# A change to a kernel

A Trainium2 kernel in raw Bass. Each change is traced through the code before it is run; then its result is given, and at the end why.

## The inputs

From the reference program:

~~~python
kernel_name = 'mk_prb_d2_jaxref_r8_1ea637'
~~~

The reference program's inputs, by name, type and shape:

~~~text
L0_attn_input_tensor: float32 [8, 512, 128]
L0_attn_in_proj_w: float32 [512, 128]
L0_attn_conv_w: float32 [256, 4]
L0_attn_conv_b: float32 [256]
L0_attn_x_proj_w: float32 [40, 256]
L0_attn_dt_proj_w: float32 [256, 8]
L0_attn_dt_proj_b: float32 [256]
L0_attn_A_log: float32 [256, 16]
L0_attn_D_skip: float32 [256]
L0_attn_out_proj_w: float32 [128, 256]
L0_attn_ln0_g: float32 [128]
L0_attn_ln0_b: float32 [128]
L0_attn_q_w: float32 [128, 128]
L0_attn_q_b: float32 [128]
L0_attn_k_w: float32 [128, 128]
L0_attn_k_b: float32 [128]
L0_attn_w_g: float32 [128, 1]
L0_attn_proj_w: float32 [128, 128]
L0_attn_proj_b: float32 [128]
L0_attn_fl_w: float32 [128, 128]
L0_attn_fl_b: float32 [128]
L0_attn_lni_g: float32 [128]
L0_attn_lni_b: float32 [128]
L0_attn_ln1_g: float32 [128]
L0_attn_ln1_b: float32 [128]
L0_attn_d1_w: float32 [512, 128]
L0_attn_d1_b: float32 [512]
L0_attn_d2_w: float32 [128, 512]
L0_attn_d2_b: float32 [128]
L0_attn_ln2_g: float32 [128]
L0_attn_ln2_b: float32 [128]
L0_ffn_W1: float32 [8, 128, 512]
L0_ffn_b1: float32 [8, 512]
L0_ffn_W2: float32 [8, 512, 128]
L0_ffn_b2: float32 [8, 128]
L0_ffn_Wr: float32 [128, 8]
L0_ffn_br: float32 [8]
L0_ffn_gamma: float32 [128]
L0_ffn_beta: float32 [128]
L1_attn_wq: float32 [1024, 128]
L1_attn_bq: float32 [1024]
L1_attn_wk: float32 [1024, 128]
L1_attn_bk: float32 [1024]
L1_attn_wv: float32 [1024, 128]
L1_attn_bv: float32 [1024]
L1_attn_wo: float32 [128, 1024]
L1_attn_bo: float32 [128]
L1_ffn_Wg: float32 [128, 8]
L1_ffn_bg: float32 [8]
L1_ffn_W1: float32 [8, 128, 512]
L1_ffn_W2: float32 [8, 512, 128]
L1_ffn_W3: float32 [8, 128, 512]
~~~

## The kernel

This version passes the check below. Parts that the changes do not touch are left out, as marked.

~~~python
from contextlib import ExitStack
import numpy as np
import concourse.bass as bass
from concourse import mybir
ALU = mybir.AluOpType
ACT = mybir.ActivationFunctionType
AX = mybir.AxisListType
F32 = mybir.dt.float32
BF16 = mybir.dt.bfloat16
U32 = mybir.dt.uint32
I32 = mybir.dt.int32
B, S, D = 8, 512, 128
# ... lines 13 to 16 left out
STATES = 16
# ... lines 18 to 20 left out
HEADS, DK = 16, 64
# ... lines 22 to 51 left out
        self.sem, self.per, self.unit, self.lead = ctx.enter_context(nc.semaphore(name)), per, unit, lead
    def at(self, b, k=None):
        k = self.per if k is None else k
        return b * (self.per * self.unit) + (self.lead * self.per + k) * self.unit
# ... lines 56 to 59 left out
        self.whole, self.sem, self.base, self.per = signal, signal.sem, base, per
    def at(self, b, k=None):
        return self.whole.at(b, self.base + (self.per if k is None else k))
# ... lines 63 to 74 left out
def build(nc, xT, weights, vecs, conv_rows, dt_w, a_log, moe, experts,
          row_biases, cos, sin, identity, causal, row_of, in_u_w, outT):
    ctx = ExitStack()
    with ctx:
# ... lines 79 to 199 left out
        scan_d = signal("scan_d", STATES)
# ... lines 201 to 283 left out
        ys_d = signal("ys_d")
        yt_mm = signal("yt_mm")
        out_d = signal("out_d")
        n1 = Norm(ctx, nc, "norm_x", X[:, :], x_in, 1e-5, xn, FT[:, :], stats[:, 0, :, 0:TILES])
        n0 = Norm(ctx, nc, "norm_0", M0, m0_d, 1e-12, CX, CSQ, stats[:, 1, :, 0:TILES])
        ni = Norm(ctx, nc, "norm_i", H, h_d, 1e-12, CX, CSQ, None)
        n_1 = Norm(ctx, nc, "norm_1", M1, m1_d, 1e-12, CX, CSQ, stats[:, 2, :, 0:TILES])
        n_2 = Norm(ctx, nc, "norm_2", M2, m2_d, 1e-12, CX, CSQ, stats[:, 3, :, 0:TILES])
        nf = Norm(ctx, nc, "norm_f", YF, yf_d, 1e-5, CX, CSQ, stats[:, 4, :, 0:TILES])
        nx = Norm(ctx, nc, "norm_x2", X2[:, :], x2_d, 1e-5, CX, CSQ, stats[:, 5, :, 0:TILES])
        qk_stats = stats[:, 6, :, :]
        g_stats = stats[:, 7, :, 0:1]
        norms = (n1, n0, ni, n_1, n_2, nf, nx)
        by_pe = [u_mm, r_mm, dt_mm, bc_mm, dp_mm, b_mm, c_mm, m_mm, q_mm, k_mm, qk_ss_mm, qs_mm, ks_mm, is_mm, qw_mm, proj_mm, fl_mm,
                 d1_mm, d2_mm, lg_mm, wb_mm, e1_mm, e2_mm, v_mm, pj_mm, sc_mm, pt_mm, pv_mm, ot_mm, wo_mm, gl_mm,
                 xtok_mm, rank_mm, xt_mm, gg_mm, ug_mm, dn_mm, yt_mm] + [n.by_pe for n in norms]
        by_act = [biased, u_silu, r_silu, soft, da_exp, qsq_d, ksq_d, q_gelu, g_act, d1_gelu, rt_act,
                  e1_gelu, v_copy, p_exp, pt_copy, ot_copy, gt_act, sl_act, xtok_c, xt_copy, yo_copy] + [n.s_square for n in norms]
        by_dve = [qk_root, kn_d, qp_d, kp_d, xn_done, dt_copy, bc_split, relu_d, delta_d, wide_d, db_mul, scan_d, hc_mul, m0_d, h_d, qn_d, gu_d,
                  gk_d, lni_d, hsm_d, m1_d, h2_d, m2_d, l0a_d, xm_d, rt_d, wb_d, yf_d, l0f_d, x2_d, xn2_d, rot_d,
                  nm_d, rec_d, o_d, x3_d, gt_d, pick_d, place_d, kept_d, sx_d, hh_d, out_d] + [n.by_dve for n in norms]
        by_pool = [du_d, skip_y, y_add, y_gate, xnb_d, rope_d, xw_d, ys_d]
        by_sp = [x_in, xb_in, *ew_in, out_st, idx_rd, swap_in, tile_rd, *mw_in, xg_in, *yo_st]
        F_STEPS = 29
        X_AFTER = {0: 1, 1: 2, 2: 3, 6: 4, 7: 5, 8: 6, 10: 7, 11: 8, 15: 9, 16: 10, 18: 11}
        TOKEN_PARTS = [("gate", 0), ("up", 0)]
        for i_ in range(1, MOE_TILES):
            TOKEN_PARTS += [("gate", i_), ("up", i_), ("down", i_ - 1)]
        TOKEN_PARTS.append(("down", MOE_TILES - 1))
        PARTS_AFTER = (0,1,2,1,2,1,2,1,2,1,2,1,2,2,2,1,2,1,2,1,1,1,1,2,2,1,2,1,2,1)
        assert len(PARTS_AFTER) == F_STEPS + 1 and sum(PARTS_AFTER) == len(TOKEN_PARTS) - 2
        EARLY = 2
        EARLY_AT = {23: ((0, 0),), 24: ((0, 1),), 25: ((0, 2), (1, 0)), 26: ((1, 1),), 27: ((1, 2),)}
        PHASE_1 = [("o", 0), ("x", 0), ("t", TOKEN_PARTS[0]), ("t", TOKEN_PARTS[1]), ("f", -1)]
        PHASE_1 += [("t", u) for u in TOKEN_PARTS[2:2 + PARTS_AFTER[0]]]
        part_ = 2 + PARTS_AFTER[0]
        for p in range(F_STEPS):
            PHASE_1.append(("f", p))
            PHASE_1 += [("t", u) for u in TOKEN_PARTS[part_:part_ + PARTS_AFTER[p + 1]]]
            part_ += PARTS_AFTER[p + 1]
            if p in X_AFTER:
                PHASE_1.append(("x", X_AFTER[p]))
            PHASE_1 += [("s", piece) for piece in EARLY_AT.get(p, ())]
        F_USES = {}
        for key, of, bank, read in (
                ("mean_x", "f", FM, (n1.s_centred, 1)), ("mamba", "b", FC, (m0_d, 1)),
                ("mean_0", "b", FB, (n0.s_centred, 1)),
                ("var_x", "f", FM, (n1.s_root, 1)), ("var_0", "b", FC, (rt_d, 1)),
                ("spread_x", "f", FM, (xn_done, 1)), ("spread_0", "b", FB, (h_d, 1)),
                ("u0", "f", FM, (u_silu, 1)), ("q", "b", FC, (qp_d, 1)), ("k", "b", FB, (kp_d, 1)),
                ("mean_i", "b", FM, (ni.s_centred, 1)), ("ss", "b", FM, (qk_root, 2)),
                ("spread_q", "b", FC, (qn_d, 1)), ("spread_k", "b", FB, (kn_d, 1)), ("spread_i", "b", FM, (lni_d, 1)),
                ("qw", "b", FC, (g_act, 1)), ("wb", "b", FB, (wb_d, 1)), ("u1", "f", FM, (u_silu, 2)),
                ("proj", "b", FB, (hsm_d, 1)), ("r0", "f", FM, (r_silu, 1)), ("fl", "b", FC, (m1_d, 1)),
                ("r1", "f", FM, (r_silu, 2)), ("mean_1", "b", FB, (n_1.s_centred, 1)),
                ("var_1", "b", FC, (n_1.s_root, 1)), ("bc", "f", FM, (bc_split, 2)), ("spread_1", "b", FB, (h2_d, 1)),
                ("dt", "f", FM, (dt_copy, 1)), ("d1_0", "b", FB, (d1_gelu, 1)), ("d1_1", "b", FC, (d1_gelu, 2)),
                ("d1_2", "b", FB, (d1_gelu, 3)), ("d1_3", "b", FC, (d1_gelu, 4)), ("d2", "b", FM, (m2_d, 1)),
                ("mean_2", "b", FB, (n_2.s_centred, 1)), ("dp0", "f", FM, (relu_d, 1)), ("var_2", "b", FC, (n_2.s_root, 1)),
                ("dp1", "f", FM, (relu_d, 2)),
                ("spread_2", "b", FB, (l0a_d, 1)),
                ("up0", "b", FC, (e1_gelu, 1)), ("up1", "b", FB, (e1_gelu, 2)), ("up2", "b", FC, (e1_gelu, 3)),
                ("up3", "b", FB, (e1_gelu, 4)), ("down0", "b", FM, (yf_d, 4)), ("up4", "b", FC, (e1_gelu, 5)),
                ("up5", "b", FB, (e1_gelu, 6)), ("up6", "b", FC, (e1_gelu, 7)), ("up7", "b", FB, (e1_gelu, 8)),
                ("down1", "b", FM, (yf_d, 5)), ("mean_f", "b", FB, (nf.s_centred, 1)), ("var_f", "b", FB, (nf.s_root, 1)),
                ("spread_f", "b", FB, (l0f_d, 1)), ("mean_n", "b", FB, (nx.s_centred, 1)),
                ("var_n", "b", FB, (nx.s_root, 1)), ("spread_n", "b", FB, (xn2_d, 1))):
            F_USES[key] = (of, bank, read)
        F_BANK = {key: bank for key, (of, bank, read) in F_USES.items()}
        n1.key, n0.key, ni.key, n_1.key, n_2.key, nf.key, nx.key = "x0i12fn"
        def read_before(key, of):
            keys = list(F_USES)
            for k in reversed(keys[:keys.index(key)]):
                if F_USES[k][0] in of and F_USES[k][1] is F_USES[key][1]:
                    return F_USES[k][0], F_USES[k][2]
            return None
        N_TILES = HEADS * TILES
        PER_PAIR = 2 * TILES
        STEPS = N_TILES // 2
        RING = [G[1], G[0], FM, G[4]]
# ... lines 364 to 371 stand in the diff
        for n_ in range(FIRST, STATES):
            at_ = (n_ - FIRST) * STEPS / (STATES - FIRST)
            for part_ in range(3):
                PIECES[int(at_ + (0.0, 0.7, 1.45)[part_])].append((n_, part_))
        PICKS_AT = {s_: [] for s_ in range(STEPS)}
        for n_ in range(FIRST, STATES):
            d_ = next(s_ for s_ in PIECES if (n_, 0) in PIECES[s_])
            h_ = next(s_ for s_ in PIECES if (n_, 2) in PIECES[s_])
            PICKS_AT[d_].append((n_, 0))
            PICKS_AT[max(d_ + 1, h_ - 1)].append((n_, 1))
        def tile_of(n):
            return n % 2, n // 2 % TILES
        def column(n):
            h, t = tile_of(n)
            return h * TILES + t
        MISC = FC
        guest = {}
        for s_ in range(STEPS):
            j_, t_ = s_ // TILES, s_ % TILES
            if s_ < 2:
                guest[s_] = (("proj", 2 + s_), (biased, 3 + s_))
            if t_ in PROJECT_AT and j_ + 2 < PAIRS:
                m_ = 2 * (j_ + 2) + PROJECT_AT.index(t_)
                guest[s_] = (("proj", m_), (biased, m_ + 1))
            if t_ == OUT_STEP and j_:
                guest[s_] = (("out", j_ - 1), (ot_copy, j_))
            if s_ == RETURN_STEP:
                guest[s_] = (("return", 0), (out_d, 0))
            if s_ in TURN_STEPS and s_ not in guest:
                g_ = TURN_STEPS.index(s_)
                guest[s_] = (("turn", g_), (xt_copy, g_ + 1))
        ring_bank, ring_free = {}, {}
        for n_ in range(N_TILES):
            ring_bank["score", n_] = RING[n_ % 4]
            ring_free["score", n_] = [(p_exp, n_ - 3)] if n_ >= 4 else [[(biased, 1)], [], [], [(biased, 2)]][n_]
        freed_ = []
        for s_, (key, freed) in guest.items():
            ring_bank[key], ring_free[key], freed_ = MISC, freed_, [freed]
        ring_bank["out", PAIRS - 1], ring_free["out", PAIRS - 1] = MISC, freed_
        for m_ in range(2):
            ring_bank["proj", m_], ring_free["proj", m_] = RING[(0, 3)[m_]], []
        assert len(set(k for k, _ in guest.values())) == len(guest)
        assert all(("turn", g_) in ring_bank for g_ in range(TURNS)) and all(("proj", m_) in ring_bank for m_ in range(2 * PAIRS))
        def ot_slot(j):
            if j < 4:
                return EW[:, :, :].rearrange("p k c -> p (k c)")[:, j * S:(j + 1) * S]
            if j < 7:
                return MW[:, SLOTS - 1, (j - 4) * S:(j - 3) * S]
            return OT
        block = ctx.enter_context(nc.Block())
        def laps(eng, front, phase_1, phase_2, late=None, finish=None):
            front(0)
            phase_1(0, None, 1)
            if late is not None:
                late()
            phase_2(0, 1, None)
            with eng.Fori(1, B - 1) as b:
                phase_1(b, b - 1, b + 1)
                phase_2(b, b + 1, b - 1)
            phase_1(B - 1, B - 2, None)
            phase_2(B - 1, None, B - 2)
            phase_1(None, B - 1, None)
            if finish is not None:
                finish(B - 1)
        def each_step(b, t, f, filter_step, token_use, front_start, attention_end, early_scan):
            for kind, k in PHASE_1:
                if kind == "f" and b is not None:
                    filter_step(b, k, f)
                if kind == "t" and t is not None:
                    token_use(t, k[0], k[1], b)
                if kind == "o" and t is not None:
                    attention_end(t, b)
                if kind == "x" and f is not None:
                    front_start(f, k, b)
                if kind == "s" and f is not None:
                    early_scan(f, k[0], k[1], b)
        @block.sync
        def _(sp):
            for s in by_sp:
                s.head_start(sp)
# ... lines 452 to 525 left out
            def phase_2(b, f, t):
                for m in range(2 * PAIRS):
                    swap_pairs(b, m)
                    if t is not None and m == STORE_AFTER:
                        store_out(t)
                    if m == ROWS_AFTER:
# ... lines 532 to 541 left out
        def _(pe):
# ... lines 543 to 627 left out
            def main_b(b, n, filtered):
                if n == EARLY:
# ... lines 630 to 737 left out
            def token_use(b, part, i, following):
                if part == "gate":
                    gate_rows(b, i)
                elif part == "up":
# ... lines 742 to 791 left out
            def values_in(b, f):
                for n in range(2 * TILES):
                    if n >= len(V_BANK):
                        pe.wait_ge(v_copy.sem, v_copy.at(b, n + 1 - len(V_BANK)))
                    elif n == 2 and f is not None:
                        pe.wait_ge(db_mul.sem, db_mul.at(f, EARLY))
# ... lines 798 to 865 left out
            def early_scan(f, n, part, b):
                if part == 0:
                    front_b(f, n, b, FM)
                elif part == 1:
# ... lines 870 to 877 left out
            def phase_2(b, f, t):
# ... lines 879 to 882 left out
                if f is not None:
                    main_b(f, EARLY, b)
                values_in(b, f)
                rows_out(b)
                if f is not None:
                    main_c(f, EARLY)
# ... lines 889 to 894 left out
                for s in range(STEPS):
                    j, t_ = s // TILES, s % TILES
                    key = guest[s][0] if s in guest else (None, None)
# ... lines 898 to 900 left out
                    if f is not None:
                        for n, part in PICKS_AT[s]:
                            if part == 0:
# ... lines 904 to 907 left out
                    if s == 0 and f is not None:
                        pe.wait_ge(hc_mul.sem, hc_mul.at(f, EARLY))
# ... lines 910 to 919 left out
                    if t_ == 0 and s + 2 < STEPS:
                        scores(b, s + 2)
                    weigh_values(b, 2 * s)
                    if t_ and s + 2 < STEPS:
                        scores(b, s + 2)
                weigh_values(b, N_TILES - 1)
# ... lines 926 to 941 left out
        def _(act):
# ... lines 943 to 950 left out
            def front_start(f, p, b):
# ... lines 952 to 964 left out
                elif p in (9, 10):
                    h = p - 9
                    if h == 0:
                        act.wait_ge(scan_d.sem, scan_d.at(f - 1))
# ... lines 969 to 976 left out
            def front_step(b, n, halves=(0, 1)):
                if n == 0 and halves[0] == 0:
                    act.wait_ge(delta_d.sem, delta_d.at(b))
                if n >= 2 and halves[0] == 0:
                    act.wait_ge(scan_d.sem, scan_d.at(b, n - 1))
# ... lines 982 to 1035 left out
            def token_use(b, part, i, following):
                if part == "down":
                    rows_done(b, i)
                if part != "gate":
# ... lines 1040 to 1062 left out
            def exponentials(b, n, f):
# ... lines 1064 to 1068 left out
                if n == 0 and f is not None:
                    act.wait_ge(y_add.sem, y_add.at(f, EARLY))
# ... lines 1071 to 1088 left out
            def early_scan(f, n, part, b):
                if part == 0:
# ... lines 1091 to 1093 left out
            def phase_2(b, f, t):
                if f is not None:
                    front_step(f, EARLY)
# ... lines 1097 to 1104 left out
                for s in range(STEPS):
                    copy_turned(b, 2 * s)
                    key = guest[s][0] if s in guest else (None, None)
                    if s + 1 < STEPS:
                        exponentials(b, 2 * s + 2, f)
                    if f is not None:
                        for n, part in PIECES[s]:
                            if part == 0:
                                front_step(f, n, (0,))
                    copy_turned(b, 2 * s + 1)
                    if f is not None:
                        for n, part in PIECES[s]:
                            if part == 0:
                                front_step(f, n, (1,))
                    if s + 1 < STEPS:
# ... lines 1120 to 1134 left out
        def _(dve):
# ... lines 1136 to 1230 left out
            def front_step(b, n, part, b_bank=FB, c_bank=FB, early=False):
                if part == 0:
# ... lines 1233 to 1236 left out
                elif part == 1:
                    dve.wait_ge(db_mul.sem, db_mul.at(b, n + 1))
                    dve.wait_ge(da_exp.sem, da_exp.at(b, 2 * n + 2))
                    dve.tensor_tensor_scan(HS[:, :, :].rearrange("p h s -> p (h s)"), DA[:, n % 2, :, :].rearrange("p h s -> p (h s)"),
                                           D1[:, :, :].rearrange("p h s -> p (h s)"), 0.0, ALU.mult, ALU.add).then_inc(scan_d.sem, 1)
                else:
                    dve.wait_ge(scan_d.sem, scan_d.at(b, n + 1))
# ... lines 1244 to 1250 left out
                    else:
# ... lines 1252 to 1256 left out
                        if n in (0, EARLY):
                            dve.wait_ge(dn_mm.sem, dn_mm.at(b - 2))
                    dve.tensor_tensor(hc, HS[:, :, :], c_bank[:, :].unsqueeze(1).to_broadcast([P, HALVES, S]), ALU.mult).then_inc(hc_mul.sem, 1)
            def early_scan(f, n, part, b):
                front_step(f, n, part, FM, FC, True)
# ... lines 1262 to 1381 left out
            def token_use(b, part, i, following):
                if part != "up":
# ... lines 1384 to 1512 left out
            def phase_2(b, f, t):
                rotate(b, 0)
                gate_logits(b)
                if f is not None:
                    front_step(f, EARLY, 0)
                rotate(b, 1)
                gate_top(b)
                if f is not None:
                    front_step(f, EARLY, 1)
# ... lines 1522 to 1524 left out
                if f is not None:
                    front_step(f, EARLY, 2)
                for s in range(STEPS):
                    j, t_ = s // TILES, s % TILES
                    key = guest[s][0] if s in guest else (None, None)
                    if s + 1 < STEPS:
# ... lines 1531 to 1542 left out
                    if f is not None:
                        for n, part in PIECES[s]:
                            front_step(f, n, part)
# ... lines 1546 to 1550 left out
            def front(b):
                for p in range(12):
                    front_start(b, p, None)
                for n in range(STATES):
                    for part in range(3):
                        front_step(b, n, part, FB, FC)
            def late():
                dve.wait_ge(s_late, n_late)
                q_w, q_b = w("wq", 0, HEADS * DK), V_[:, VECS["bq"][0]:VECS["bq"][0] + PAIRS]
                dve.tensor_scalar(q_w, q_w, DK ** -0.5, None, ALU.mult).then_inc(s_made, 1)
                dve.tensor_scalar(q_b, q_b, DK ** -0.5, None, ALU.mult).then_inc(s_made, 1)
                dve.wait_ge(s_made, 17)
            def finish(t):
                give_back(t, G[0])
            laps(dve, front, phase_1, phase_2, late, finish)
        @block.gpsimd
        def _(pool):
            for s in by_pool:
                s.head_start(pool)
            pool.wait_ge(s_const, n_loads)
            pool.tensor_tensor(conv_w[:, TAPS - 1, :], conv_w[:, TAPS - 1, :], in_u, ALU.mult).then_inc(s_made, 1)
            def front_skip(b):
                pool.wait_ge(m_mm.sem, m_mm.at(b - 1))
                pool.wait_ge(u_silu.sem, u_silu.at(b))
                pool.sem_inc(pool_passed, 1)
                for h in range(HALVES):
                    pool.tensor_scalar(Y[:, h, :], US[:, h, :], vec("D_skip", h), None, ALU.mult).then_inc(skip_y.sem, 1)
            def front_du(b):
                pool.wait_ge(db_mul.sem, db_mul.at(b - 1))
                pool.wait_ge(delta_d.sem, delta_d.at(b))
                pool.tensor_tensor(DU[:, :, :], DELTA[:, :, :], US[:, :, :], ALU.mult).then_inc(du_d.sem, 1)
            def front_copy(b):
                pool.wait_ge(yf_d.sem, yf_d.at(b - 1))
                pool.wait_ge(xn_done.sem, xn_done.at(b))
                pool.sem_inc(pool_passed, 1)
                pool.tensor_copy(XNB[:, :], xn).then_inc(xnb_d.sem, 1)
            def front_step(b, n, early=False):
                if n == 0:
                    pool.wait_ge(skip_y.sem, skip_y.at(b))
                else:
                    pool.wait_ge(y_add.sem, y_add.at(b, n))
                pool.wait_ge(hc_mul.sem, hc_mul.at(b, n + 1))
                pool.tensor_tensor(Y[:, :, :], Y[:, :, :], HC_EARLY if early else HC[:, n % 2, :, :], ALU.add).then_inc(y_add.sem, 1)
            def front_end(b):
                pool.wait_ge(y_add.sem, y_add.at(b))
                pool.wait_ge(r_silu.sem, r_silu.at(b))
                pool.tensor_tensor(Y[:, :, :], Y[:, :, :], SR[:, :, :], ALU.mult).then_inc(y_gate.sem, 1)
            def add_rotated(b, m):
                rotated = QK[:, m // 2 % 2, m % 2, :]
                pool.wait_ge(biased.sem, biased.at(b, m + 1))
                pool.tensor_tensor(rotated, rotated, cos_t[:, :], ALU.mult).then_inc(rope_d.sem, 1)
                pool.wait_ge(rope_d.sem, rope_d.at(b, 2 * m + 1))
                pool.wait_ge(swap_in.sem, swap_in.at(b, 2 * m + 2))
                pool.tensor_tensor(rotated, rotated, REG[:, 8 + m % 2, :], ALU.add).then_inc(rope_d.sem, 1)
            def gather(t, n):
                if n == 0:
                    for k in range(SLOTS):
                        pool.wait_ge(yo_st[k].sem, yo_st[k].at(t))
                    pool.wait_ge(kept_d.sem, kept_d.at(t))
                    pool.wait_ge(yt_mm.sem, yt_mm.at(t - 1))
                    pool.sem_inc(pool_passed, 1)
                k, c = n // TILES, n % TILES
                pool.indirect_dma_start(out=YG[:, k, c, :], out_offset=None, in_=y_rows,
                                        in_offset=bass.IndirectOffsetOnAxis(ap=place_kept[:, k, c:c + 1], axis=0)).then_inc(yg_in.sem, 16)
            def add_picks(t):
                pool.wait_ge(yg_in.sem, yg_in.at(t))
                pool.tensor_tensor(YS, YG[:, 0, :, :], YG[:, 1, :, :], ALU.add).then_inc(ys_d.sem, 1)
            def weigh_rows(b):
                pool.wait_ge(xg_in.sem, xg_in.at(b - 1))
                pool.wait_ge(gt_d.sem, gt_d.at(b))
                pool.wait_ge(xtok_c.sem, xtok_c.at(b))
                for k, rows in enumerate(picked_rows):
                    if k:
                        pool.wait_ge(xw_d.sem, xw_d.at(b, k))
                    pool.tensor_tensor(rows[:, :, :], XTOK[:, :, :], gate_s[:, :, 27 + k:28 + k].to_broadcast([P, TILES, D]), ALU.mult).then_inc(xw_d.sem, 1)
            def scatter(b, n):
                if n == 0:
                    pool.wait_ge(s_rows, 17)
                    pool.wait_ge(xw_d.sem, xw_d.at(b))
                    pool.wait_ge(place_d.sem, place_d.at(b))
                    pool.sem_inc(pool_passed, 1)
                k, c = n // TILES, n % TILES
                pool.indirect_dma_start(out=x_rows, out_offset=bass.IndirectOffsetOnAxis(ap=place_i[:, k, c:c + 1], axis=0),
                                        in_=picked_rows[k][:, c, :], in_offset=None).then_inc(sc_in.sem, 16)
            def phase_1(b, t, f):
                if f is not None:
                    front_skip(f)
                    front_du(f)
# ... lines 1639 to 1665 stand in the diff
            def front(b):
                front_skip(b)
                front_du(b)
                front_copy(b)
                for n in range(STATES):
                    front_step(b, n)
                front_end(b)
            def late():
                pool.wait_ge(s_late, n_late)
            def finish(t):
                for n in range(PICKS * TILES):
                    gather(t, n)
                add_picks(t)
            laps(pool, front, phase_1, phase_2, late, finish)
def lay_out(inputs):
    L0, L1 = "L0_attn_", "L1_attn_"
    g = {k: np.asarray(v) for k, v in inputs.items()}
    def stack_rows(t):
        n = t.shape[0] // P
        return t.reshape(n, P, -1).transpose(1, 0, 2).reshape(P, -1)
    in_w, x_w = g[L0 + "in_proj_w"].T, g[L0 + "x_proj_w"].T
    bc = x_w[:, RANK:]
    named = {
        "in_res": in_w[:, INNER:],
        "x_bc": stack_rows(np.concatenate([bc, bc, bc], 1)), "x_dt": stack_rows(x_w[:, :RANK]),
        "out_proj": stack_rows(g[L0 + "out_proj_w"].T), "q": g[L0 + "q_w"].T, "k": g[L0 + "k_w"].T,
        "proj": g[L0 + "proj_w"].T, "fl": g[L0 + "fl_w"].T, "d1": g[L0 + "d1_w"].T, "d2": stack_rows(g[L0 + "d2_w"].T),
        "router": g["L0_ffn_Wr"], "gate": g["L1_ffn_Wg"],
        "wq": g[L1 + "wq"].T, "wk": g[L1 + "wk"].T,
        "wv": g[L1 + "wv"].T, "wo": stack_rows(g[L1 + "wo"].T),
    }
    weights = np.concatenate([named[k] for k in WEIGHTS], 1)
    vecs = {"dt_b": g[L0 + "dt_proj_b"], "gamma": g["L0_ffn_gamma"], "beta": g["L0_ffn_beta"]}
    for k in VECS:
        if k not in vecs:
            vecs[k] = g[(L1 if k in ("bq", "bk", "bv", "bo") else L0) + k]
    columns = np.concatenate([vecs[k].reshape(-1, P).T for k in VECS], 1)
    e_w1, e_w2 = g["L0_ffn_W1"], g["L0_ffn_W2"]
    experts = np.concatenate([
        e_w1, e_w2.reshape(EXPERTS, CHUNKS, P, D).transpose(0, 2, 1, 3).reshape(EXPERTS, P, -1),
        g["L0_ffn_b1"].reshape(EXPERTS, CHUNKS, P).transpose(0, 2, 1), g["L0_ffn_b2"][:, :, None]], 2)
    row_biases = np.concatenate([g["L0_ffn_br"], g["L1_ffn_bg"], np.arange(EXPERTS, dtype=np.float32),
                                 np.arange(TILES, dtype=np.float32) * MOE_ROWS, np.arange(20, dtype=np.float32)])
    moe = np.concatenate([g["L1_ffn_W1"], g["L1_ffn_W3"], g["L1_ffn_W2"].reshape(EXPERTS, CHUNKS, P, D).transpose(0, 2, 1, 3).reshape(EXPERTS, P, -1)], 2)
    theta = np.float32(10000.0) ** (np.arange(0, DK, 2, dtype=np.float32) / np.float32(DK))
    freqs = np.arange(S, dtype=np.float32)[:, None] * (np.float32(1.0) / theta)[None, :]
    angle = np.concatenate([freqs, freqs], -1).T
    sign = np.where(np.arange(DK) % 2 == 0, np.float32(-1), np.float32(1))[:, None]
    cos = np.tile(np.cos(angle), (2, 1)).astype(np.float32)
    sin = np.tile((np.sin(angle) * sign).reshape(DK // 2, 2, S)[:, ::-1].reshape(DK, S), (2, 1)).astype(np.float32)
    causal = np.where(np.arange(P)[None, :] > np.arange(P)[:, None], np.float32(MASKED), np.float32(0))
    row_of = (np.arange(96)[:, None] % 32 == np.arange(2 * STATES)[None, :]).astype(np.float32)
    arrays = {
        "xT": g[L0 + "input_tensor"].transpose(0, 2, 1), "weights": weights, "vecs": columns,
        "conv_rows": g[L0 + "conv_w"].T, "dt_w": g[L0 + "dt_proj_w"].T,
        "a_log": g[L0 + "A_log"].reshape(HALVES, P, STATES).transpose(1, 0, 2),
        "moe": moe,
        "experts": experts, "row_biases": row_biases, "cos": cos, "sin": sin,
        "identity": np.eye(P, dtype=np.float32), "causal": causal, "row_of": row_of, "in_u_w": in_w[:, :INNER],
    }
    return {k: np.ascontiguousarray(v) for k, v in arrays.items()}
def program(nc, shapes):
    args = [nc.dram_tensor(k, s, F32, kind="ExternalInput").ap() for k, s in shapes.items()]
    out = nc.dram_tensor("outT", (B, D, S), F32, kind="ExternalOutput").ap()
    build(nc, *args, out)
def kernel(**inputs):
    import concourse.bacc as bacc
    from concourse.bass_utils import run_bass_kernel_spmd
    arrays = lay_out(inputs)
    nc = bacc.Bacc("TRN2", target_bir_lowering=False, num_devices=1)
    program(nc, {k: v.shape for k, v in arrays.items()})
    r = run_bass_kernel_spmd(nc, [arrays], core_ids=[0])
    return np.ascontiguousarray(r.results[0]["outT"].transpose(0, 2, 1))
~~~

## The check

Each version is built for the chip and then run in the instruction-level simulator with its race detector on. The run must end, and the outputs must be finite and agree with the reference within bounds. A version can fail by a data race, a semaphore race, a deadlock, NaN or inf, wrong values, a read of memory that it has not written, or a refusal by the build. The simulator fills memory that was never written with NaN and refuses most reads of bytes that still belong to an earlier tile.

## Change 1, to the kernel above

~~~diff
--- before.py
+++ after.py
@@ -364,8 +364,11 @@
         V_BANK = [G[2], G[3], FM, G[0]]
         PROJECT_AT, OUT_STEP = (2, 3), 1
         PLACE_AT, NUMBER_AT, KEEP_AT, RETURN_STEP = 2, 9, 19, 12
-        GATHER_AT, ADD_AT, WEIGH_AT, SCATTER_AT = (1, 4, 5, 6, 9, 12, 13, 14), 17, 15, (20, 21, 22, 25, 28, 29, 30, 33)
-        STORE_AFTER, ROWS_AFTER = 9, 11
+        ROWS_WITH = {EARLY: (("gather", 0), ("gather", 1)), EARLY + 1: (("gather", 2), ("gather", 3)), EARLY + 2: (("gather", 4), ("gather", 5)),
+                     EARLY + 3: (("gather", 6), ("gather", 7)), EARLY + 4: (("weigh", 0), ("add", 0)),
+                     EARLY + 5: (("scatter", 0), ("scatter", 1)), EARLY + 6: (("scatter", 2), ("scatter", 3)),
+                     EARLY + 7: (("scatter", 4), ("scatter", 5)), EARLY + 8: (("scatter", 6), ("scatter", 7))}
+        STORE_AFTER, ROWS_AFTER = 9, 13
         TURN_STEPS = (24, 26, 27, 28)
         FIRST = EARLY + 1
         PIECES = {s_: [] for s_ in range(STEPS)}
@@ -1639,27 +1642,34 @@
                     front_copy(f)
                     for n in range(EARLY):
                         front_step(f, n, True)
+            def moved_rows(b, f, t, k):
+                if k not in ROWS_WITH:
+                    return
+                if f is not None:
+                    pool.wait_ge(scan_d.sem, scan_d.at(f, k + 1))
+                for what, i in ROWS_WITH[k]:
+                    if what == "gather" and t is not None:
+                        gather(t, i)
+                    elif what == "add" and t is not None:
+                        add_picks(t)
+                    elif what == "weigh":
+                        weigh_rows(b)
+                    elif what == "scatter":
+                        scatter(b, i)
             def phase_2(b, f, t):
                 add_rotated(b, 0)
                 add_rotated(b, 1)
+                moved_rows(b, f, t, EARLY)
                 if f is not None:
                     front_step(f, EARLY)
-                for n in range(N_TILES):
-                    s = n // 2
-                    key = guest[s][0] if n % 2 == 0 and s in guest else (None, None)
-                    if t is not None and n in GATHER_AT:
-                        gather(t, GATHER_AT.index(n))
-                    if t is not None and n == ADD_AT:
-                        add_picks(t)
-                    if n == WEIGH_AT:
-                        weigh_rows(b)
-                    if n in SCATTER_AT:
-                        scatter(b, SCATTER_AT.index(n))
+                for s in range(STEPS):
+                    key = guest[s][0] if s in guest else (None, None)
                     if key[0] == "proj":
                         add_rotated(b, key[1])
-                    if f is not None and n % 2:
-                        for k, part in PIECES[s]:
-                            if part == 2:
+                    for k, part in PIECES[s]:
+                        if part == 2:
+                            moved_rows(b, f, t, k)
+                            if f is not None:
                                 front_step(f, k)
                 if f is not None:
                     front_end(f)
~~~

### Trace

1. The diff, hunk by hunk.
 - Constants: `GATHER_AT, ADD_AT, WEIGH_AT, SCATTER_AT` give way to `ROWS_WITH`, keyed by scan state k = 2..10. `ROWS_AFTER` goes from 11 to 13 (SP queue).
 - New `moved_rows` on Pool: a wait on `scan_d`, then gathers (`YG`, `yg_in`), `weigh_rows` (`picked_rows`, `xw_d`), `add_picks` (`YS`, `ys_d`) and scatters (`x_rows`, `sc_in`).
 - Pool `phase_2`: `moved_rows(b, f, t, EARLY)` goes before `front_step(f, EARLY)`. The loop over 64 tiles becomes a loop over 32 steps, and each part-2 piece calls `moved_rows` before `front_step`. No tile, bank or shape changes.

2. Coverage. `HEADS` is 16, and `TILES` = 4 fits S = 512 over P = 128, so `N_TILES` = 64, `STEPS` = 32 and `FIRST` = 3. Part 2 of state k lands at int((k-3)*32/13 + 1.45): k=3 at step 1, 4 at 3, 5 at 6, 6 at 8, 7 at 11, 8 at 13, 9 at 16, 10 at 18, and 15 at 30. Gathers 0,1 come before the loop, 2,3 at step 1, 4,5 at 3, 6,7 at 6. Weigh and add come at 8; scatters 0,1 at 11, 2,3 at 13, 4,5 at 16, 6,7 at 18. Every index 0..7 appears once and in order, so `n == 0` still performs the opening waits. The counts of `yg_in`, `sc_in`, `xw_d` and `ys_d` per batch are unchanged.

3. The ends of the batch loop. For b=0, `t` is None: gathers and adds are skipped while weigh and scatters run, as the old guards did. For b=7, `f` is None: the piece loop no longer hides under `f is not None`, `moved_rows` skips the scan wait, and `front_step` is guarded. `finish(B - 1)` still performs the last gathers. The middle trip has f=b+1, t=b-1, and `scan_d.at(f, k + 1)` has the same form as ACT's `scan_d.at(b, n - 1)`. No trip loses work.

4. Can the new scan wait hang? State k's scan increments `scan_d` to k+1 for that batch, so the wait asks for exactly that scan. `front_step(f, k)` directly afterwards waits `hc_mul.at(b, n + 1)`, and DVE issues that multiply only after `dve.wait_ge(scan_d.sem, scan_d.at(b, n + 1))`. The new wait is therefore weaker than one Pool already makes. The scan itself waits for `db_mul` and `da_exp`, and ACT's `da_exp` waits for `scan_d.at(b, n - 1)`; neither printed chain needs the row moves. For k=2, DVE runs `rotate(b, 1)` before the scan, and Pool has issued both `add_rotated` calls by then. No cycle closes here.

5. Is `scan_d` safe with another waiter? Its printed increment is the single `.then_inc(scan_d.sem, 1)` on DVE, and each scan's following multiply waits for it. Pool only compares. Different increments cannot meet the wait out of order.

6. Can a row move block Pool before something its own inputs need? `gather(t, 0)` waits `yo_st.at(t)`, `kept_d.at(t)` and `yt_mm.at(t - 1)`, now before `front_step(f, 2)` and `add_rotated(b, 2)`. With t=b-1, all of `TOKEN_PARTS` belong to `PHASE_1`: the assert counts len-2 parts after the first two. So the last down part is issued before this phase 2. `kept_d` of t belongs to the previous batch, and so does the return that consumes `yt_mm` of t-1. The SP lines that issue the stores are left out; the printed SP loop begins directly with `swap_pairs`, so nothing printed places them behind swap 2.

7. The return. Guest step 12 produces `out_d`, and SP's `store_out(t)` sits after swap 9. The add comes at step 8, after `add_rotated` 7 (step 7), where it also stood before (n=17, step 8). Swap 10 is first needed at step 14. Hence `ys_d` arrives before SP's block at `store_out` matters.

8. The new `ROWS_AFTER`. Does SP wait for the scatters while Pool waits for a swap? Its body is left out; assume it waits for all of `sc_in`. The proj guests put m=11 at step 15, 12 at step 18, 13 at 19, 14 at 22. At step 18 Pool runs `add_rotated(b, 12)` before scatters 6,7. With the old value 11, SP would wait for the scatters before swap 12, which Pool needs first: a cycle. With 13, swaps 12 and 13 are issued before the wait, and the scatters are issued at step 18. Swap 14 is needed only at 22. Any transposes of the fetched rows are in `TURN_STEPS` from 24, after swap 13's step 19, so SP issues their loads without needing a later step. The suspected cycle is avoided by that very constant.

9. Weigh and scatter inputs. `weigh_rows` still waits `gt_d`, `xtok_c` and the previous `xg_in`; it moves from step 7 to 8. `add_picks` follows it, as at 15 and 17 before. `scatter(b, 0)` keeps `s_rows`, `xw_d` and `place_d`, moving from step 10 to 11, past the numbers 2 and 9 of `PLACE_AT` and `NUMBER_AT`. `KEEP_AT` = 19 now follows the last scatter by one step; whether it waits for `sc_in` is left out, but if it does, Pool has issued the scatters at 18 without needing step 19. All waits travel inside the functions.

10. The earlier gather and old memory. Gathers 0,1 formerly followed `y_add.at(f, 2)`, `hc_mul.at(f, 3)` and `biased`/`swap_in` of m=2; now they do not. Could `YG` overlay `HC_EARLY`, still being read by the unfinished early Y add? ACT's `y_add.wait` before `exponentials` n=0, `y_add.at(f, EARLY)`, suggests that the early buffer shares memory with something the softmax writes throughout phase 2, when `YG` is live too. The ordinary `HC` is also live in this phase. The layout lines are left out, so this is support and not proof. The previous add, which reads `YG`, is covered by `yt_mm.at(t - 1)`: the PE turn follows `ys_d`.

11. DMA ordering. The Trainium skill says that two DMAs through the same engine are not ordered and that only the full semaphore count shows that data landed. `add_picks` waits `yg_in.at(t)`, the full count of eight gathers, so pairing them changes nothing. Scatters read `picked_rows` after the complete `xw_d`. Both stay Pool-issued and touch no PSUM, and the operands are unchanged.

12. Weighing. No printed line yields a cycle, a missed transfer or a loose count. The riskiest access is the early gather into `YG`; its reuse is closed by `pool.wait_ge(yt_mm.sem, yt_mm.at(t - 1))` and its source by the `yo_st` waits. The riskiest order, the SP wait against swap 12, is closed by `ROWS_AFTER` = 13. The remaining risk is an unseen overlay of `YG`. The forecast is that the version passes.

Verdict before the run: it passes the check (chance of passing: 81 in 100).

### Result

The version passed the check.

## Why change 1 passed

A near version deadlocked:

~~~text
DeadlockException: Deadlock detected!
simulate(): machine quiescent with 9 timeline(s) still parked — deadlock:
  Core 0: SP waits for PL, PL waits for SP.
  The program has branches, so an instruction said to be still to come may never run.
  Core 0: SP is stuck at I-200 (EventSemaphore, just before kernel.py:472): sc_in (Sem213) is 96 and must be >= 128. PL I-12048 (DMACopy, kernel.py:1636) would add 16, but comes 2 instructions after I-12044, where PL is stuck; 17 more instructions would add to it.
[cut]
~~~

From that version to this one:

~~~diff
--- before.py
+++ after.py
@@ -369,5 +369,5 @@
                      EARLY + 5: (("scatter", 0), ("scatter", 1)), EARLY + 6: (("scatter", 2), ("scatter", 3)),
                      EARLY + 7: (("scatter", 4), ("scatter", 5)), EARLY + 8: (("scatter", 6), ("scatter", 7))}
-        STORE_AFTER, ROWS_AFTER = 9, 11
+        STORE_AFTER, ROWS_AFTER = 9, 13
         TURN_STEPS = (24, 26, 27, 28)
         FIRST = EARLY + 1
~~~

The easiest break was between SP's swaps and Pool's scatters. SP runs `swap_pairs(b, m)` in order and does its row work at `m == ROWS_AFTER`; that body is left out, but the message shows SP stuck needing `sc_in` at 128, which is eight scatters of 16.

State 10's part 2 falls at step int(7·32/13 + 1.45) = 18, so scatters 6 and 7 come there. The projection for m=12 is also guest of step 18, and Pool calls `add_rotated(b, 12)` first, which waits `swap_in.at(b, 2 * m + 2)`.

In the near version, with 11, SP waits before swap 12. Its run shows `sc_in` at 96, exactly six scatters, SP waiting for Pool and Pool for SP. Pool's stuck wait is likely the one for swap 12.

With `STORE_AFTER, ROWS_AFTER = 9, 13`, swaps 12 and 13 precede the wait, and swap 14 is not needed until step 22. Pool therefore passes step 18 and issues the last two scatters. In the earlier passing kernel, 11 was safe because its last scatter was at n=33, step 16, before step 18. The rule comes from the code's queue orders; the message confirms the cycle.

On a chip. No chip run of this version is shown, and a pass in the simulator leaves that open.

The trace in hindsight. The forecast was right. Step 8 decided it: it placed `add_rotated(b, 12)` before scatters 6 and 7 at step 18 and named the cycle that 11 would make, which the near run shows. Step 8 assumed SP's wait for all of `sc_in`; the message's 128 supports it. Its remark on the loads for the turns rested on left-out lines, as did step 6 on the stores, step 9 on `KEEP_AT` and step 10 on the `YG` layout and PE's turn. The pass settles in the simulator that no hang or detected overlap follows from the earlier gathers; the layout itself stays unseen.

To carry over. When DMA issues are moved later on one queue, find the other queue's wait for their full count, and check that every item the first queue needs before its last issue is sent ahead of that wait.
